# A change to a kernel

A Trainium2 kernel in Tile for eight cores. Each change is traced through the code before it is run; then its result is given, and at the end why.

## The inputs

From the reference program:

~~~python
kernel_name = 'mk_cond_resid_d2_seqx_r8_08b205'
~~~

The reference program's inputs, by name, type and shape, before any split over the cores:

~~~text
x: bfloat16 [128, 32, 256]
cond_2048: bfloat16 [128, 256]
L0_cond_W_emb: bfloat16 [256, 512]
L0_cond_b_emb: bfloat16 [512]
L0_cond_g_norm: bfloat16 [256]
L0_cond_W_qkv: bfloat16 [256, 768]
L0_cond_g_q: bfloat16 [16]
L0_cond_g_k: bfloat16 [16]
L0_cond_W_out: bfloat16 [256, 256]
L1_cond_W_ih: bfloat16 [256, 768]
L1_cond_W_hh: bfloat16 [256, 768]
L1_cond_b_ih: bfloat16 [768]
L1_cond_b_hh: bfloat16 [768]
~~~

## The kernel

This version passes the check below. Lines that stand in the diff are not repeated here, as marked.

~~~python
import concourse.bass as bass
import concourse.tile as tile
from concourse import mybir
from concourse.masks import make_identity
BF = mybir.dt.bfloat16
F32 = mybir.dt.float32
AF = mybir.ActivationFunctionType
OP = mybir.AluOpType
ET = mybir.EngineType
AX = mybir.AxisListType
def input_shard_spec():
    sh = ("core_a", "core_b", "hbm")
    return {"x": (sh, None, None), "cond_2048": (sh, None)}
def kernel(tc, ins, outs):
    nc = tc.nc
    out = outs[0]
    V_, A_, P_, T_ = nc.vector, nc.scalar, nc.gpsimd, nc.tensor
# ... lines 18 to 25 stand in the diff
        wqkv = sb.tile([128, 2, 768], BF, name="wqkv")
        wout = sb.tile([128, 2, 256], BF, name="wout")
        wih = sb.tile([128, 2, 768], BF, name="wih")
        whh = sb.tile([128, 2, 768], BF, name="whh")
        bemb = sb.tile([1, 512], BF, name="bemb")
        gn = sb.tile([1, 256], BF, name="gn")
        gqk = sb.tile([1, 2, 16], BF, name="gqk")
# ... lines 33 to 316 stand in the diff
~~~

## The check

Each version is built for the chip and then run in the instruction-level simulator with its race detector on. The run must end, and the outputs must be finite and agree with the reference within bounds. A version can fail by a data race, a semaphore race, a deadlock, NaN or inf, wrong values, a read of memory that it has not written, or a refusal by the build. The simulator fills memory that was never written with NaN and refuses most reads of bytes that still belong to an earlier tile. Tile gives a tile its slot at its first write; tiles of one tag take their slots in the order in which the code first writes them, while other ready work may be reordered; a deadlock over slots is found when the kernel is built. The race detector takes semaphore waits and drains, with what follows from them, as order. Queue order serves between TensorE's matmuls and transposes, except in the row-tile case below; on another engine it does not order a compute instruction's write after an earlier compute instruction's read, whatever the distance. It also counts as data races, when nothing orders them, two engines on one PSUM bank and 32-partition quadrant, reads included; two matmuls from different row tiles of one tiling mode into one bank and quadrant; and two Pool instructions in which different Q7 cores both read or both write the same 16 partitions, the cores being counted from each operand's start partition. A wait on an engine's compute instruction covers its earlier compute instructions. Most reads of SBUF or PSUM bytes last written under another tensor's name are refused, padding included.

## Change 1, to the kernel above

~~~diff
--- before.py
+++ after.py
@@ -18,8 +18,9 @@
     def row(ap, n):
         return ap.rearrange("(o n) -> o n", o=1)
     def mm(o, l, r, start, stop=True):
-        T_.matmul(o, lhsT=l, rhs=r, start=start, stop=stop, skip_group_check=True)
-    with tc.sbuf_pool(name="sb", bufs=1) as sb:
+        return T_.matmul(o, lhsT=l, rhs=r, start=start, stop=stop, skip_group_check=True)
+    with tc.sbuf_pool(name="sb", bufs=1) as sb, tc.psum_pool(name="ps", bufs=1) as psp:
+        PS = psp.tile([128, 8, 512], F32, name="PS")
         x_sb = sb.tile([128, 4, 256], BF, name="x_sb")
         cond = sb.tile([16, 256], BF, name="cond")
         wemb = sb.tile([128, 2, 512], BF, name="wemb")
@@ -33,284 +34,370 @@
         bias2 = sb.tile([2, 768], BF, name="bias2")
         xin = ins["x"][:, :, :].rearrange("(g j) t c -> g t j c", j=4)
         for g in range(4):
-            nc.sync.dma_start(out=x_sb[32 * g:32 * g + 32], in_=xin[g])
-        nc.scalar.dma_start(out=cond[:], in_=ins["cond_2048"][:, :])
-        nc.scalar.dma_start(out=wemb[:], in_=ins["L0_cond_W_emb"][:, :].rearrange("(k p) n -> p k n", p=128))
-        nc.scalar.dma_start(out=wqkv[:], in_=ins["L0_cond_W_qkv"][:, :].rearrange("(k p) n -> p k n", p=128))
-        nc.gpsimd.dma_start(out=bemb[:], in_=row(ins["L0_cond_b_emb"][:], 512))
-        nc.gpsimd.dma_start(out=gn[:], in_=row(ins["L0_cond_g_norm"][:], 256))
-        nc.gpsimd.dma_start(out=gqk[:, 0], in_=row(ins["L0_cond_g_q"][:], 16))
-        nc.gpsimd.dma_start(out=gqk[:, 1], in_=row(ins["L0_cond_g_k"][:], 16))
-        nc.sync.dma_start(out=wout[:], in_=ins["L0_cond_W_out"][:, :].rearrange("(k p) n -> p k n", p=128))
-        nc.sync.dma_start(out=wih[:], in_=ins["L1_cond_W_ih"][:, :].rearrange("(k p) n -> p k n", p=128))
-        nc.sync.dma_start(out=whh[:], in_=ins["L1_cond_W_hh"][:, :].rearrange("(k p) n -> p k n", p=128))
-        nc.gpsimd.dma_start(out=bias2[0:1, :], in_=row(ins["L1_cond_b_ih"][:], 768))
-        nc.gpsimd.dma_start(out=bias2[1:2, :], in_=row(ins["L1_cond_b_hh"][:], 768))
+            (nc.sync, nc.scalar)[g % 2].dma_start(out=x_sb[32 * g:32 * g + 32], in_=xin[g])
+        nc.sync.dma_start(out=cond[:], in_=ins["cond_2048"][:, :])
+        nc.sync.dma_start(out=wemb[:], in_=ins["L0_cond_W_emb"][:, :].rearrange("(k p) n -> p k n", p=128))
+        nc.sync.dma_start(out=wqkv[:], in_=ins["L0_cond_W_qkv"][:, :].rearrange("(k p) n -> p k n", p=128))
+        P_.dma_start(out=bemb[:], in_=row(ins["L0_cond_b_emb"][:], 512))
+        P_.dma_start(out=gn[:], in_=row(ins["L0_cond_g_norm"][:], 256))
         ident = sb.tile([128, 128], BF, name="ident")
         make_identity(nc, ident[:])
         mask8 = sb.tile([128, 8], BF, name="mask8")
         P_.memset(mask8[:], 1.0)
         P_.affine_select(out=mask8[:], in_=mask8[:], pattern=[[-16, 8]], compare_op=OP.is_ge, fill=0.0, base=0, channel_multiplier=1)
         P_.affine_select(out=mask8[:], in_=mask8[:], pattern=[[16, 8]], compare_op=OP.is_ge, fill=0.0, base=15, channel_multiplier=-1)
-        ones = sb.tile([128, 256], BF, name="ones")
+        P_.dma_start(out=gqk[:, 0], in_=row(ins["L0_cond_g_q"][:], 16))
+        P_.dma_start(out=gqk[:, 1], in_=row(ins["L0_cond_g_k"][:], 16))
+        nc.sync.dma_start(out=wout[:], in_=ins["L0_cond_W_out"][:, :].rearrange("(k p) n -> p k n", p=128))
+        nc.sync.dma_start(out=wih[:], in_=ins["L1_cond_W_ih"][:, :].rearrange("(k p) n -> p k n", p=128))
+        nc.sync.dma_start(out=whh[:], in_=ins["L1_cond_W_hh"][:, :].rearrange("(k p) n -> p k n", p=128))
+        P_.dma_start(out=bias2[0:1, :], in_=row(ins["L1_cond_b_ih"][:], 768))
+        P_.dma_start(out=bias2[1:2, :], in_=row(ins["L1_cond_b_hh"][:], 768))
+        A_.preload_act_table_set("natural_log_exp_and_others")
+        ones = sb.tile([128, 512], BF, name="ones")
         V_.memset(ones[:], 1.0)
+        eps = sb.tile([128, 1], F32, name="eps")
+        V_.memset(eps[:], 1e-6)
         selc = sb.tile([2, 128, 2], BF, name="selc")
         V_.memset(selc[:], 0.5)
         V_.memset(selc[0:1, :, 0], 0.0)
         V_.memset(selc[0:1, :, 1], 1.0)
-        eps = sb.tile([128, 1], F32, name="eps")
-        V_.memset(eps[:], 1e-6)
-        identh = sb.tile([128, 128], BF, name="identh")
-        V_.tensor_scalar_mul(identh[:], ident[:], 0.5)
         bl = sb.tile([128, 4, 32], BF, name="bl")
         V_.memset(bl[:], 0.0)
-        for i in range(4):
-            V_.tensor_copy(bl[:, i, 8 * i:8 * i + 8], mask8[:])
+        qtm = sb.tile([128, 2, 4, 4, 4, 32], BF, name="qtm")
+        P_.memset(qtm[:], 0.0)
+        trz = sb.tile([128, 32, 2], F32, name="trz")
+        P_.memset(trz[:], 0.0)
+        identh = sb.tile([128, 128], BF, name="identh")
         E32 = sb.tile([32, 4, 128], BF, name="E32")
-        V_.tensor_copy(E32[:].rearrange("p i (h d) -> p (i h) d", d=16), ident[0:32, 0:32].unsqueeze(2).to_broadcast([32, 32, 16]))
-        mask4 = sb.tile([128, 4, 32], BF, name="mask4")
-        V_.tensor_copy(mask4[0:64], mask8[0:64, 0:4].unsqueeze(2).to_broadcast([64, 4, 32]))
-        V_.tensor_copy(mask4[64:128], mask8[64:128, 4:8].unsqueeze(2).to_broadcast([64, 4, 32]))
+        mask2 = sb.tile([128, 2, 32], BF, name="mask2")
         mc = sb.tile([128, 2], F32, name="mc")
-        V_.tensor_reduce(mc[:], mask8[:].rearrange("p (a s) -> p s a", s=2), op=OP.add, axis=AX.X)
         idm = sb.tile([128, 2, 128], BF, name="idm")
         wom = sb.tile([128, 2, 2, 256], BF, name="wom")
-        for s in range(2):
-            V_.tensor_scalar_mul(idm[:, s], ident[:], mc[:, s:s + 1])
-            V_.tensor_scalar_mul(wom[:, s], wout[:], mc[:, s:s + 1])
-        qtm = sb.tile([128, 2, 4, 4, 4, 32], BF, name="qtm")
-        P_.memset(qtm[:], 0.0)
         wa = sb.tile([128, 2, 768], BF, name="wa")
         wb = sb.tile([128, 2, 768], BF, name="wb")
         G = sb.tile([128, 2, 16], BF, name="G")
         SH = sb.tile([128, 2, 16], BF, name="SH")
         condT = sb.tile([128, 2, 16], BF, name="condT")
         kcol = sb.tile([128, 1], F32, name="kcol")
+        cols = sb.tile([128, 4], F32, name="cols")
         S = sb.tile([128, 2, 33, 16], BF, name="S")
         Bm = [sb.tile([128, 2, 16], BF, name=f"Bm{i}") for i in range(2)]
         Am = [sb.tile([128, 2, 16], BF, name=f"Am{i}") for i in range(2)]
-        trz = sb.tile([128, 32, 2], F32, name="trz")
-        P_.memset(trz[:], 0.0)
         tz = [sb.tile([128, 32], F32, name=f"tz{i}") for i in range(2)]
         xm = sb.tile([128, 2, 512], BF, name="xm")
+        xms = sb.tile([128, 2, 512], BF, name="xms")
         vt = sb.tile([128, 4, 256], BF, name="vt")
-        kbd = sb.tile([128, 2, 16, 4, 32], BF, name="kbd")
+        kbd = sb.tile([128, 2, 16, 2, 32], BF, name="kbd")
         x2T = sb.tile([128, 2, 32, 16], BF, name="x2T")
-        with tc.psum_pool(name="psA", bufs=1) as ps, tc.sbuf_pool(name="sbA", bufs=2) as sa:
-            pm = ps.tile([128, 512], F32, name="pm")
-            pm2 = pm[:].bitcast(BF) if False else None
+        kqs = sb.tile([128, 4, 512], BF, name="kqs")
+        sq = [sb.tile([128, 512], BF, name=f"sq{i}") for i in range(4)]
+        kh = [sb.tile([128, 512], BF, name=f"kh{i}") for i in range(2)]
+        lnr = [sb.tile([32, 512], F32, name=f"lnr{i}") for i in range(2)]
+        rT = [sb.tile([32, 512], BF, name=f"rT{i}") for i in range(2)]
+        gqx = sb.tile([1, 2, 8, 16], BF, name="gqx")
+        ssq = sb.tile([128, 4], F32, name="ssq")
+        rr = sb.tile([128, 4], F32, name="rr")
+        junk = [sb.tile([128, 256], BF, name=f"junk{i}") for i in range(4)]
+        dg = [sb.tile([128, 128], BF, name=f"dg{i}") for i in range(4)]
+        every = sb.tile([128, 4, 8, 256], BF, name="every")
+        stage = sb.tile([128, 4, 256], BF, name="stage")
+        pm = PS[:, 0]
+        for k in range(2):
+            mm(pm[:, k * 16:k * 16 + 16], cond[:, k * 128:k * 128 + 128], ident[0:16, 0:16], k == 0)
+        V_.tensor_copy(condT[:], pm[:, 0:32].rearrange("p (k b) -> p k b", k=2))
+        for j in range(4):
+            if j % 2 == 0:
+                A_.activation(junk[j][:], x_sb[:, j], AF.Square, accum_out=ssq[:, j:j + 1])
+            else:
+                V_.scalar_tensor_tensor(junk[j][:], x_sb[:, j], 1.0, x_sb[:, j], OP.mult, OP.mult, accum_out=ssq[:, j:j + 1])
+        A_.activation(rr[:], ssq[:], AF.Ln, scale=1.0 / 256, bias=eps[:])
+        A_.activation(rr[:], rr[:], AF.Exp, scale=-0.5)
+        for m in range(2):
+            mm(pm[:, 128 + m:129 + m], gn[:, m * 128:m * 128 + 128], ones[0:1, 0:1], False)
+        for m in range(4):
+            o = pm[:, 64 + m * 16:80 + m * 16]
+            mm(o, bemb[:, m * 128:m * 128 + 128], ones[0:1, 0:16], False)
             for k in range(2):
-                mm(pm[:, k * 16:k * 16 + 16], cond[:, k * 128:k * 128 + 128], ident[0:16, 0:16], k == 0)
-            A_.copy(condT[:], pm[:, 0:32].rearrange("p (k b) -> p k b", k=2))
-            for m in range(4):
-                o = pm[:, 64 + m * 16:80 + m * 16]
-                mm(o, bemb[:, m * 128:m * 128 + 128], ones[0:1, 0:16], False)
+                mm(o, wemb[:, k, m * 128:m * 128 + 128], condT[:, k], False)
+        V_.tensor_copy(cols[:, 0:2], pm[:, 128:130])
+        V_.scalar_tensor_tensor(G[:], pm[:, 64:96].rearrange("p (m b) -> p m b", m=2), 1.0, cols[:, 0:2].unsqueeze(2).to_broadcast([128, 2, 16]), OP.add, OP.mult)
+        V_.tensor_copy(SH[:], pm[:, 96:128].rearrange("p (m b) -> p m b", m=2))
+        bc = lambda a: a.rearrange("p (g j) -> p j g", j=4).unsqueeze(3).to_broadcast([128, 4, 4, 32])
+        tok = lambda a: a.rearrange("p (j g t) -> p j g t", j=4, g=4)
+        for j in range(4):
+            V_.tensor_scalar_mul(dg[j][:], ident[:], rr[:, j:j + 1])
+            for k in range(2):
+                mm(PS[:, 1 + k, j * 128:j * 128 + 128], x_sb[:, j, k * 128:k * 128 + 128], dg[j][:], j == 0)
+        pkq = lambda i: PS[:, 3 + i]
+        for i in range(4):
+            c0 = (256 if i < 2 else 0) + (i % 2) * 128
+            for k in range(2):
+                mm(tok(pkq(i)), wqkv[:, k, c0:c0 + 128], bc(SH[:, k]), k == 0)
+        for k in range(2):
+            V_.tensor_tensor(tok(xm[:, k]), tok(PS[:, 1 + k]), bc(G[:, k]), OP.mult)
+            P_.tensor_tensor(tok(xms[:, k]), tok(xm[:, k]), bc(SH[:, k]), OP.add)
+        for i in range(4):
+            V_.tensor_copy(bl[:, i, 8 * i:8 * i + 8], mask8[:])
+        V_.tensor_copy(E32[:].rearrange("p i (h d) -> p (i h) d", d=16), ident[0:32, 0:32].unsqueeze(2).to_broadcast([32, 32, 16]))
+        V_.tensor_reduce(mc[:], mask8[:].rearrange("p (a s) -> p s a", s=2), op=OP.add, axis=AX.X)
+        V_.tensor_copy(mask2[:], mc[:].unsqueeze(2).to_broadcast([128, 2, 32]))
+        for i in range(4):
+            c0 = (256 if i < 2 else 0) + (i % 2) * 128
+            for k in range(2):
+                mm(pkq(i), wqkv[:, k, c0:c0 + 128], xm[:, k], False)
+        ssb = [PS[:, 7], PS[:, 0]]
+        rbb = [PS[:, 1], PS[:, 7], PS[:, 2], PS[:, 3]]
+        for w in range(2):
+            for i in (2 * w, 2 * w + 1):
+                if w == 0:
+                    A_.copy(kqs[:, i], pkq(i))
+                else:
+                    V_.tensor_copy(kqs[:, i], pkq(i))
+                V_.tensor_tensor(sq[i][:], kqs[:, i], kqs[:, i], OP.mult)
+                mm(ssb[w][0:32, :], bl[:, i], sq[i][:], i % 2 == 0)
+            A_.activation(lnr[w][:], ssb[w][0:32, :], AF.Ln, scale=1.0 / 16, bias=eps[0:32])
+            A_.activation(rT[w][:], lnr[w][:], AF.Exp, scale=-0.5)
+        V_.tensor_copy(gqx[:], gqk[:].unsqueeze(2).to_broadcast([1, 2, 8, 16]))
+        for s in range(2):
+            mm(PS[:, 2, s:s + 1], gqx[:, s].rearrange("o h d -> o (h d)"), ones[0:1, 0:1], s == 0)
+        V_.tensor_copy(cols[:, 2:4], PS[:, 2, 0:2])
+        V_.scalar_tensor_tensor(kcol[:], cols[:, 2:3], 0.25, cols[:, 3:4], OP.mult, OP.mult)
+        for i in range(2):
+            mm(rbb[i], E32[:, i], rT[0][:], True)
+            V_.scalar_tensor_tensor(kh[i][:], kqs[:, i], kcol[:], rbb[i], OP.mult, OP.mult)
+            V_.tensor_tensor(kbd[:, i], kh[i][:].rearrange("p (b k) -> p b k", k=32).unsqueeze(2).to_broadcast([128, 16, 2, 32]), mask2[:].unsqueeze(1).to_broadcast([128, 16, 2, 32]), OP.mult)
+        for i in (2, 3):
+            mm(rbb[i], E32[:, i], rT[1][:], True)
+        def q_mult(c, half):
+            dst = qtm[:, half, c].rearrange("p g j (i t) -> p g (j i) t", t=8)[:, :, 0:16:5, :].rearrange("p g j t -> p j g t")
+            sl = lambda a: tok(a)[:, :, :, c * 8:c * 8 + 8]
+            V_.tensor_tensor(dst, sl(kqs[:, 2 + half]), sl(rbb[2 + half]), OP.mult)
+        for half in range(2):
+            q_mult(0, half)
+        for jj in range(2):
+            pv = PS[:, jj]
+            for j2 in range(2):
+                j = jj * 2 + j2
                 for k in range(2):
-                    mm(o, wemb[:, k, m * 128:m * 128 + 128], condT[:, k], False)
-            for m in range(2):
-                mm(pm[:, 128 + m:129 + m], gn[:, m * 128:m * 128 + 128], ones[0:1, 0:1], False)
-            gqx = sb.tile([1, 2, 8, 16], BF, name="gqx")
-            V_.tensor_copy(gqx[:], gqk[:].unsqueeze(2).to_broadcast([1, 2, 8, 16]))
-            for s in range(2):
-                mm(pm[:, 130 + s:131 + s], gqx[:, s].rearrange("o h d -> o (h d)"), ones[0:1, 0:1], False)
-            cols = sb.tile([128, 4], F32, name="cols")
-            V_.tensor_copy(cols[:], pm[:, 128:132])
-            V_.scalar_tensor_tensor(kcol[:], cols[:, 2:3], 0.25, cols[:, 3:4], OP.mult, OP.mult)
-            V_.scalar_tensor_tensor(G[:], pm[:, 64:96].rearrange("p (m b) -> p m b", m=2), 1.0, cols[:, 0:2].unsqueeze(2).to_broadcast([128, 2, 16]), OP.add, OP.mult)
-            V_.tensor_copy(SH[:], pm[:, 96:128].rearrange("p (m b) -> p m b", m=2))
-            V_.tensor_scalar_mul(S[:, :, 0], condT[:], 2.0)
-            V_.tensor_scalar_mul(Bm[0][:], condT[:], -2.0)
-            ssq = sb.tile([128, 4], F32, name="ssq")
-            rr = sb.tile([128, 4], F32, name="rr")
-            xnT = [ps.tile([128, 512], F32, name=f"xnT{k}") for k in range(2)]
-            for j in range(4):
-                junk = sa.tile([128, 256], BF, name="junk")
-                A_.activation(junk[:], x_sb[:, j], AF.Square, accum_out=ssq[:, j:j + 1])
-            A_.activation(rr[:], ssq[:], AF.Ln, scale=1.0 / 256, bias=eps[:])
-            A_.activation(rr[:], rr[:], AF.Exp, scale=-0.5)
-            for j in range(4):
-                dg = sa.tile([128, 128], BF, name="dg")
-                V_.tensor_scalar_mul(dg[:], ident[:], rr[:, j:j + 1])
-                for k in range(2):
-                    mm(xnT[k][:, j * 128:j * 128 + 128], x_sb[:, j, k * 128:k * 128 + 128], dg[:], j == 0)
-            for k in range(2):
-                xk = xm[:, k].rearrange("p (j g t) -> p j g t", j=4, g=4)
-                bc = lambda a: a.rearrange("p (g j) -> p j g", j=4).unsqueeze(3).to_broadcast([128, 4, 4, 32])
-                V_.tensor_tensor(xk, xnT[k][:].rearrange("p (j g t) -> p j g t", j=4, g=4), bc(G[:, k]), OP.mult)
-                V_.tensor_tensor(xk, xk, bc(SH[:, k]), OP.add)
-            nbank = [ps.tile([128, 512], F32, name=f"nb{i}") for i in range(2)]
-            kqb = [ps.tile([128, 512], F32, name=f"kq{i}") for i in range(2)]
-            pss = pm
-            kqs = sb.tile([128, 4, 512], BF, name="kqs")
-            for i in range(4):
-                pk = kqb[i % 2]
-                c0 = (256 if i < 2 else 0) + (i % 2) * 128
-                for k in range(2):
-                    mm(pk[:], wqkv[:, k, c0:c0 + 128], xm[:, k], k == 0)
-                A_.copy(kqs[:, i], pk[:])
-                sq = sa.tile([128, 512], BF, name="sq")
-                V_.tensor_tensor(sq[:], kqs[:, i], kqs[:, i], OP.mult)
-                mm(pss[0:32, :], bl[:, i], sq[:], i == 0)
-            lnr = sb.tile([32, 512], F32, name="lnr")
-            rT = sb.tile([32, 512], BF, name="rT")
-            A_.activation(lnr[:], pss[0:32, :], AF.Ln, scale=1.0 / 16, bias=eps[0:32])
-            A_.activation(rT[:], lnr[:], AF.Exp, scale=-0.5)
-            for i in range(4):
-                half = i % 2
-                rb = nbank[i % 2]
-                mm(rb[:], E32[:, i], rT[:], True)
-                if i < 2:
-                    kh = sa.tile([128, 512], BF, name="kh")
-                    V_.scalar_tensor_tensor(kh[:], kqs[:, i], kcol[:], rb[:], OP.mult, OP.mult)
-                    V_.tensor_tensor(kbd[:, half], kh[:].rearrange("p (b k) -> p b k", k=32).unsqueeze(2).to_broadcast([128, 16, 4, 32]), mask4[:].unsqueeze(1).to_broadcast([128, 16, 4, 32]), OP.mult)
-                else:
-                    for c in range(4):
-                        dst = qtm[:, half, c].rearrange("p g j (i t) -> p g (j i) t", t=8)[:, :, 0:16:5, :].rearrange("p g j t -> p j g t")
-                        sl = lambda a: a.rearrange("p (j g t) -> p j g t", j=4, g=4)[:, :, :, c * 8:c * 8 + 8]
-                        V_.tensor_tensor(dst, sl(kqs[:, i]), sl(rb[:]), OP.mult)
-            for jj in range(2):
-                pv = nbank[jj]
-                for j2 in range(2):
-                    j = jj * 2 + j2
-                    for k in range(2):
-                        mm(pv[:, j2 * 256:j2 * 256 + 256], xm[:, k, j * 128:j * 128 + 128], wqkv[:, k, 512:768], j2 == 0 and k == 0)
-                A_.copy(vt[:, jj * 2:jj * 2 + 2], pv[:].rearrange("p (j c) -> p j c", j=2))
-        V_.tensor_scalar_mul(wa[:, :, 0:512], whh[:, :, 0:512], 0.25)
-        V_.tensor_scalar_mul(wa[:, :, 512:768], whh[:, :, 512:768], 0.125)
-        V_.tensor_scalar_mul(wb[:, :, 0:512], whh[:, :, 0:512], -0.5)
-        V_.tensor_scalar_mul(wb[:, :, 512:768], whh[:, :, 512:768], -0.25)
-        with tc.psum_pool(name="psB", bufs=1) as ps, tc.sbuf_pool(name="sbB", bufs=2) as sa:
-            for c in range(4):
-                L = ps.tile([128, 2, 512], F32, name="L")
-                for q in range(2):
-                    rows = slice(64 * q, 64 * q + 64)
-                    for half in range(2):
-                        for j in range(4):
+                    mm(pv[:, j2 * 256:j2 * 256 + 256], xms[:, k, j * 128:j * 128 + 128], wqkv[:, k, 512:768], j2 == 0 and k == 0)
+            A_.copy(vt[:, jj * 2:jj * 2 + 2], pv.rearrange("p (j c) -> p j c", j=2))
+        for s in range(2):
+            V_.tensor_scalar_mul(idm[:, s], ident[:], mc[:, s:s + 1])
+            V_.tensor_scalar_mul(wom[:, s], wout[:], mc[:, s:s + 1])
+        pts = [[sb.tile([128, 16, 32], BF, name=f"{n}{i}") for i in range(2)] for n in ("pe", "pt")]
+        oTs = [sb.tile([128, 2, 2, 4, 32], BF, name=f"oT{i}") for i in range(2)]
+        sms = [sb.tile([128, 16], F32, name=f"sm{i}") for i in range(2)]
+        rss = [sb.tile([128, 16], F32, name=f"rs{i}") for i in range(2)]
+        nms = [sb.tile([128, 4, 4], BF, name=f"nm{i}") for i in range(2)]
+        def attention(c):
+            b0 = 4
+            cb = 128 * (c % 2)
+            Lb = PS[:, b0:b0 + 4, cb:cb + 128]
+            pe, pt = pts[0][c % 2], pts[1][c % 2]
+            oT, sm, rs, nm = oTs[c % 2], sms[c % 2], rss[c % 2], nms[c % 2]
+            ops = []
+            def logits(half, jj):
+                for j in (2 * jj, 2 * jj + 1):
+                    for g in range(4):
+                        for r in range(4):
+                            rows = slice(32 * r, 32 * r + 32)
+                            mm(PS[32 * g:32 * g + 32, b0 + r, cb + half * 64:cb + half * 64 + 64], qtm[rows, half, c, g, j],
+                               kbd[rows, half, j * 4 + g].rearrange("p h k -> p (h k)"), half == 0 and j == 0)
+            for half in range(2):
+                for jj in range(2):
+                    ops.append(("P", lambda half=half, jj=jj: logits(half, jj)))
+            def vmax(u):
+                v = Lb[:, 2 * u:2 * u + 2].rearrange("p r (h k) -> p r h k", k=32)
+                V_.tensor_reduce(nm[:, 2 * u:2 * u + 2], v, op=OP.max, axis=AX.X, negate=True)
+            def submax(u):
+                for r in (2 * u, 2 * u + 1):
+                    mm(PS[:, b0 + r, cb:cb + 128].rearrange("p (h k) -> p h k", k=32), ident[:], nm[:, r].unsqueeze(2).to_broadcast([128, 4, 32]), False)
+            def exp(u):
+                A_.activation(pe[:, 8 * u:8 * u + 8].rearrange("p (r h) k -> p r (h k)", r=2), Lb[:, 2 * u:2 * u + 2], AF.Exp)
+            def tr(u):
+                V_.transpose(pt[:, 8 * u:8 * u + 8].rearrange("p h k -> p (h k)"), pe[:, 8 * u:8 * u + 8].rearrange("p h k -> p (h k)"))
+            for u in range(2):
+                ops.append(("D", lambda u=u: vmax(u)))
+                ops.append(("P", lambda u=u: submax(u)))
+                ops.append(("A", lambda u=u: exp(u)))
+            def sums(u):
+                h = slice(8 * u, 8 * u + 8)
+                V_.tensor_reduce(sm[:, h], pe[:, h], op=OP.add, axis=AX.X)
+                V_.reciprocal(rs[:, h], sm[:, h])
+            def norm(u):
+                h = slice(8 * u, 8 * u + 8)
+                P_.tensor_tensor(pe[:, h], pe[:, h], rs[:, h].unsqueeze(2).to_broadcast([128, 8, 32]), OP.mult)
+            for u in range(2):
+                ops.append(("D", lambda u=u: sums(u)))
+                ops.append(("L", lambda u=u: norm(u)))
+                ops.append(("D", lambda u=u: tr(u)))
+            ptv = pt[:].rearrange("p (r f s) x -> p r f s x", r=4, f=2)
+            def av(u):
+                for half in range(2):
+                    for j in range(4):
+                        for r in (2 * u, 2 * u + 1):
+                            h0 = half * 128 + r * 32
                             for g in range(4):
-                                mm(L[32 * g:32 * g + 32, q, half * 128:half * 128 + 128], qtm[rows, half, c, g, j],
-                                   kbd[rows, half, j * 4 + g].rearrange("p h k -> p (h k)"), half == 0 and j == 0)
-                nmax = sa.tile([128, 2, 8], BF, name="nmax")
-                for q in range(2):
-                    V_.tensor_reduce(nmax[:, q], L[:, q, 0:256].rearrange("p (h k) -> p h k", k=32), op=OP.max, axis=AX.X, negate=True)
-                    mm(L[:, q, 0:256].rearrange("p (h k) -> p h k", k=32), ident[:], nmax[:, q].unsqueeze(2).to_broadcast([128, 8, 32]), False)
-                pt = sa.tile([128, 16, 32], BF, name="pt")
-                pe = sa.tile([128, 16, 32], BF, name="pe")
-                for q in range(2):
-                    A_.activation(pe[:, q * 8:q * 8 + 8], L[:, q, 0:256].rearrange("p (h k) -> p h k", k=32), AF.Exp)
-                V_.transpose(pt[:].rearrange("p h k -> p (h k)"), pe[:].rearrange("p h k -> p (h k)"))
-                O = ps.tile([128, 4, 512], F32, name="O")
-                ptv = pt[:].rearrange("p (q f a s) x -> p q f a s x", q=2, f=2, a=2, s=2)
-                for q in range(2):
-                    for hp in range(2):
-                        cg = (q * 2 + hp) * 32
-                        for g in range(4):
-                            rows = slice(32 * g, 32 * g + 32)
-                            mm(O[cg:cg + 32, g, 128:256].rearrange("p (f s x) -> p f s x", f=2, s=2), ones[rows, 0:32], ptv[rows, q, :, hp], True)
-                for half in range(2):
-                    for q in range(2):
-                        for hp in range(2):
-                            cg = (q * 2 + hp) * 32
-                            h0 = half * 128 + (q * 2 + hp) * 32
-                            for j in range(4):
-                                for g in range(4):
-                                    rows = slice(32 * g, 32 * g + 32)
-                                    ov = O[cg:cg + 32, g, 0:128].rearrange("p (f s j t) -> p f s j t", f=2, s=2, j=4)
-                                    mm(ov[:, half, :, j, :], vt[rows, j, h0:h0 + 32], ptv[rows, q, half, hp, :, j * 8:j * 8 + 8], False)
-                sm = sa.tile([128, 4, 128], F32, name="sm")
-                A_.activation(sm[:], O[:, :, 128:256], AF.Ln)
-                A_.activation(sm[:], sm[:], AF.Exp, scale=-1.0)
-                oT = sa.tile([128, 2, 2, 4, 32], BF, name="oT")
-                V_.tensor_tensor(oT[:].rearrange("p f s g x -> p g (f s) x"), O[:, :, 0:128].rearrange("p g (h x) -> p g h x", x=32), sm[:].rearrange("p g (h x) -> p g h x", x=32), OP.mult)
-                X = ps.tile([128, 2, 4, 4, 8], F32, name="X")
+                                rows = slice(32 * g, 32 * g + 32)
+                                ov = PS[32 * r:32 * r + 32, b0 + g, cb:cb + 128].rearrange("p (f s j t) -> p f s j t", f=2, s=2, j=4)
+                                mm(ov[:, half, :, j, :], vt[rows, j, h0:h0 + 32], ptv[rows, r, half, :, j * 8:j * 8 + 8], half == 0 and j == 0)
+            for u in range(2):
+                ops.append(("P", lambda u=u: av(u)))
+            hx = lambda a: a.rearrange("p g (h x) -> p g h x", x=32)
+            oTv = oT[:].rearrange("p f s g x -> p g (f s) x")
+            def evo(u):
+                A_.copy(oTv[:, 2 * u:2 * u + 2], hx(PS[:, b0 + 2 * u:b0 + 2 * u + 2, cb:cb + 128]))
+            for u in range(2):
+                ops.append(("A", lambda u=u: evo(u)))
+            X = PS[:, 6, 256:512].rearrange("p (m g j t) -> p m g j t", m=2, g=4, j=4)
+            def proj_x():
                 for m in range(2):
                     for j in range(4):
                         mm(X[:, m, :, j, :], x_sb[:, j, m * 128:m * 128 + 128], ident[:].rearrange("p (g t) -> p g t", g=4)[:, :, c * 8:c * 8 + 8], m == 0 and j == 0)
+            def proj_o(m):
+                xo = X[:, m].rearrange("p g j t -> p (g j t)")
+                for s in range(2):
+                    mm(xo, idm[:, s], oT[:, m, s].rearrange("p g x -> p (g x)"), False)
+                for half in range(2):
+                    for s in range(2):
+                        mm(xo, wom[:, s, half, m * 128:m * 128 + 128], oT[:, half, s].rearrange("p g x -> p (g x)"), False)
+            ops.append(("P", proj_x))
+            ops.append(("P", lambda: proj_o(0)))
+            ops.append(("P", lambda: proj_o(1)))
+            def evx():
+                A_.copy(x2T[:, :, c * 8:c * 8 + 8, :].rearrange("p m t b -> p m b t"), X.rearrange("p m g j t -> p m (g j) t"))
+            ops.append(("A", evx))
+            return ops
+        atts = [attention(c) for c in range(4)]
+        for e, f in atts[0][:4]:
+            f()
+        for half in range(2):
+            q_mult(1, half)
+        for e, f in atts[0][4:]:
+            f()
+        A_.preload_act_table_set("exp_and_others")
+        V_.tensor_scalar_mul(wb[:, :, 0:512], whh[:, :, 0:512], -0.5)
+        V_.tensor_scalar_mul(wb[:, :, 512:768], whh[:, :, 512:768], -0.25)
+        V_.tensor_scalar_mul(wa[:, :, 0:512], whh[:, :, 0:512], 0.25)
+        V_.tensor_scalar_mul(wa[:, :, 512:768], whh[:, :, 512:768], 0.125)
+        V_.tensor_scalar_mul(S[:, :, 0], condT[:], 2.0)
+        V_.tensor_scalar_mul(Bm[0][:], condT[:], -2.0)
+        V_.tensor_scalar_mul(identh[:], ident[:], 0.5)
+        for c in range(2, 4):
+            for half in range(2):
+                q_mult(c, half)
+        R = [PS[:, 0, 0:256], PS[:, 2, 0:256]]
+        Z = [PS[:, 0, 256:512], PS[:, 2, 256:512]]
+        N = [PS[:, 1], PS[:, 3]]
+        so = PS[:, 7, 256:320]
+        nn = PS[:, 7, 320:352]
+        def warm(n):
+            for _ in range(n):
+                mm(PS[:, 7, 384:512], ident[:], ones[:, 0:128], False)
+        def gi_bias(g, gate):
+            p = g % 2
+            onev = ones[0:2, 0:128].rearrange("p (t b) -> p t b", t=8)
+            for c in range(2):
+                m = slice(gate * 256 + c * 128, gate * 256 + c * 128 + 128)
+                if gate < 2:
+                    Wv = (R, Z)[gate][p].rearrange("p (t c b) -> p t c b", t=8, c=2)
+                    mm(Wv[:, :, c, :], bias2[:, m], onev, gate == 0 and c == 0)
+                else:
+                    Nv = N[p].rearrange("p (t c b s) -> p t c b s", t=8, c=2, s=2)
+                    mm(Nv[:, :, c, :, :].rearrange("p t b s -> p t (b s)"), bias2[:, m], selc[:].rearrange("p (t b) s -> p t (b s)", t=8), c == 0)
+        def gi_main(g, gate):
+            p = g % 2
+            xs = lambda k: x2T[:, k, g * 8:(g + 1) * 8, :]
+            for c in range(2):
+                m = slice(gate * 256 + c * 128, gate * 256 + c * 128 + 128)
+                for k in range(2):
+                    if gate < 2:
+                        o = (R, Z)[gate][p].rearrange("p (t c b) -> p t c b", t=8, c=2)[:, :, c, :]
+                    else:
+                        o = N[p].rearrange("p (t c b s) -> p t c b s", t=8, c=2, s=2)[:, :, c, :, 1]
+                    mm(o, wih[:, k, m], xs(k), False)
+        def hmm(t, gate, W, v):
+            p = (t // 8) % 2
+            tl = t % 8
+            for c in range(2):
+                m = slice(gate * 256 + c * 128, gate * 256 + c * 128 + 128)
+                for k in range(2):
+                    if gate < 2:
+                        mm((R, Z)[gate][p][:, tl * 32 + c * 16:tl * 32 + c * 16 + 16], W[:, k, m], v[:, k, :], False)
+                    else:
+                        mm(N[p][:, tl * 64 + c * 32:tl * 64 + c * 32 + 32].rearrange("p (b s) -> p b s", s=2), W[:, k, m],
+                           v[:, k, :].unsqueeze(2).to_broadcast([128, 16, 2]), False)
+        v3 = lambda a: a.rearrange("p (c b) -> p c b", c=2)
+        with tc.collective(replica_groups=[list(range(8))], shared_outs=[every[:]], sems=4) as cc, \
+                tc.manual_schedule(engines={ET.PE, ET.Activation, ET.DVE}):
+            def out_pe(c):
                 for m in range(2):
-                    xo = X[:, m].rearrange("p g j t -> p (g j t)")
-                    for s in range(2):
-                        mm(xo, idm[:, s], oT[:, m, s].rearrange("p g x -> p (g x)"), False)
-                    for half in range(2):
-                        for s in range(2):
-                            mm(xo, wom[:, s, half, m * 128:m * 128 + 128], oT[:, half, s].rearrange("p g x -> p (g x)"), False)
-                A_.copy(x2T[:, :, c * 8:c * 8 + 8, :].rearrange("p m t b -> p m b t"), X[:].rearrange("p m g j t -> p m (g j) t"))
-        every = sb.tile([128, 4, 8, 256], BF, name="every")
-        stage = sb.tile([128, 4, 256], BF, name="stage")
-        with tc.psum_pool(name="psC", bufs=1) as ps, tc.collective(replica_groups=[list(range(8))], shared_outs=[every[:]], sems=4) as cc:
-            R = [ps.tile([128, 512], F32, name=f"R{i}") for i in range(2)]
-            Z = [ps.tile([128, 512], F32, name=f"Z{i}") for i in range(2)]
-            N = [ps.tile([128, 512], F32, name=f"N{i}") for i in range(2)]
-            act = ps.tile([128, 512], F32, name="act")
-            misc = ps.tile([128, 512], F32, name="misc")
-            so = act[:, 0:64]
-            nn = act[:, 64:96]
-            def gi_ops(g):
-                p = g % 2
-                xs = lambda k: x2T[:, k, g * 8:(g + 1) * 8, :]
-                Rv = R[p][:, 0:256].rearrange("p (t c b) -> p t c b", t=8, c=2)
-                Zv = Z[p][:, 0:256].rearrange("p (t c b) -> p t c b", t=8, c=2)
-                Nv = N[p][:].rearrange("p (t c b s) -> p t c b s", t=8, c=2, s=2)
-                ops = []
-                onev = ones[0:2, 0:128].rearrange("p (t b) -> p t b", t=8)
-                for gate, W in ((0, Rv), (1, Zv)):
-                    for c in range(2):
-                        m = slice(gate * 256 + c * 128, gate * 256 + c * 128 + 128)
-                        o = W[:, :, c, :]
-                        ops.append((o, bias2[:, m], onev, c == 0))
-                        for k in range(2):
-                            ops.append((o, wih[:, k, m], xs(k), False))
-                for c in range(2):
-                    m = slice(512 + c * 128, 512 + c * 128 + 128)
-                    ops.append((Nv[:, :, c, :, :].rearrange("p t b s -> p t (b s)"), bias2[:, m], selc[:].rearrange("p (t b) s -> p t (b s)", t=8), c == 0))
-                    for k in range(2):
-                        ops.append((Nv[:, :, c, :, 1], wih[:, k, m], xs(k), False))
-                return ops
-            def hmm(t, gate, W, v):
-                p = (t // 8) % 2
-                tl = t % 8
-                for c in range(2):
-                    m = slice(gate * 256 + c * 128, gate * 256 + c * 128 + 128)
-                    for k in range(2):
-                        if gate < 2:
-                            mm((R, Z)[gate][p][:, tl * 32 + c * 16:tl * 32 + c * 16 + 16], W[:, k, m], v[:, k, :], False)
-                        else:
-                            mm(N[p][:, tl * 64 + c * 32:tl * 64 + c * 32 + 32].rearrange("p (b s) -> p b s", s=2), W[:, k, m],
-                               v[:, k, :].unsqueeze(2).to_broadcast([128, 16, 2]), False)
-            def emit_out(c):
-                for m in range(2):
-                    o = misc[:, m * 128:m * 128 + 128]
+                    o = PS[:, 5, 256 + m * 128:384 + m * 128]
                     mm(o, x2T[:, m, c * 8:c * 8 + 8, :].rearrange("p t b -> p (t b)"), ident[:], m == 0)
                     mm(o, S[:, m, c * 8 + 1:c * 8 + 9, :].rearrange("p t b -> p (t b)"), identh[:], False)
-                V_.tensor_copy(stage[:, c], misc[:, 0:256])
+            def out_ev(c):
+                A_.copy(stage[:, c], PS[:, 5, 256:512])
+            def out_send(c):
                 cc.remote_dma_broadcast_einops(every[:, c], stage[:, c], remote_sem=cc.sems[c], repeat="R p f -> S p R f")
                 cc.wait_inc(cc.sems[c], 16, acquire=[every[:, c]])
                 for t in range(8):
                     nc.sync.dma_start(out=out[:, c * 8 + t, :].rearrange("(r b) e -> b r e", r=8), in_=every[t * 16:t * 16 + 16, c])
-            for o in gi_ops(0):
-                mm(*o)
-            pend = []
+            for gate in range(3):
+                gi_bias(0, gate)
+            for e, f in atts[1][:4]:
+                f()
+            fill = {}
+            def put(t, *fs):
+                fill.setdefault(t, []).extend(fs)
+            for c in range(1, 4):
+                b = 8 * (c - 1)
+                P = [f for e, f in atts[c] if e == "P"]
+                A = [f for e, f in atts[c] if e == "A"]
+                D = [f for e, f in atts[c] if e == "D"]
+                L = [f for e, f in atts[c] if e == "L"]
+                if c > 1:
+                    put(b - 2, P[0], P[1])
+                    put(b - 1, P[2], P[3], D[0])
+                else:
+                    put(0, D[0])
+                put(b, D[1], P[4], A[0], lambda c=c: gi_bias(c, 0))
+                put(b + 1, P[5], A[1], D[2], L[0], lambda c=c: gi_bias(c, 1), lambda c=c: gi_bias(c, 2))
+                put(b + 2, D[4], L[1], D[3])
+                if c > 1:
+                    put(b + 2, lambda c=c: out_pe(c - 2))
+                    put(b + 3, lambda c=c: out_ev(c - 2))
+                    put(b + 4, lambda c=c: out_send(c - 2))
+                put(b + 3, D[5], P[6])
+                put(b + 4, P[7], A[2], A[3])
+                put(b + 5, P[8], P[9], P[10], A[4])
+                put(b + 6, lambda c=c: gi_main(c, 0))
+                put(b + 7, lambda c=c: gi_main(c, 2), lambda c=c: gi_main(c, 1))
+            put(24, lambda: out_pe(2))
+            put(25, lambda: out_ev(2))
+            put(26, lambda: out_send(2))
             for t in range(32):
                 p = (t // 8) % 2
                 tl = t % 8
-                if tl == 0 and t < 24:
-                    pend = gi_ops(t // 8 + 1)
                 q = t % 2
                 if t > 0:
                     for gate in (0, 1, 2):
                         hmm(t, gate, wa, Am[q])
                 for gate in (0, 1, 2):
+                    if t == 0:
+                        gi_main(0, gate)
                     hmm(t, gate, wb, Bm[q])
-                for o in pend[:3]:
-                    mm(*o)
-                pend = pend[3:]
                 A_.activation(trz[:, :, 1], R[p][:, tl * 32:tl * 32 + 32], AF.Tanh, scale=0.5)
                 A_.activation(tz[q][:], Z[p][:, tl * 32:tl * 32 + 32], AF.Tanh, scale=0.5)
                 V_.tensor_tensor_scan(so, trz[:].rearrange("p a s -> p (a s)"), N[p][:, tl * 64:tl * 64 + 64], 0.0, OP.mult, OP.add)
                 An = Am[1 - q][:]
                 Bn = Bm[1 - q][:]
-                v3 = lambda a: a.rearrange("p (c b) -> p c b", c=2)
                 V_.scalar_tensor_tensor(An, v3(tz[q][:]), 1.0, S[:, :, t], OP.add, OP.mult)
                 A_.activation(nn, so.rearrange("p (a s) -> p a s", s=2)[:, :, 1], AF.Tanh)
                 V_.scalar_tensor_tensor(Bn, v3(tz[q][:]), 1.0, v3(nn), OP.subtract, OP.mult)
                 V_.scalar_tensor_tensor(S[:, :, t + 1], An, 0.5, Bn, OP.mult, OP.subtract)
-                if tl == 7:
-                    emit_out(t // 8)
+                for f in fill.get(t, []):
+                    f()
+            out_pe(3)
+            out_ev(3)
+            out_send(3)
~~~

### Trace

1. The hunks in order.
 - `mm` returns the instruction. One pool holds `PS`, [128, 8, 512] fp32, which replaces psA, psB and psC.
 - Load queues and constants move. New names include `mask2`, `xms`, `sq`, `kh`, `lnr`, `rT`, `dg`, `junk` and `gqx`. `qtm` and `trz` are cleared on Pool.
 - Norm and QKV use banks 0-7 by hand. SH enters q and k through a separate matmul.
 - `attention(c)` uses banks 4-7 at columns `cb`, with X in bank 6 columns 256:512. Normalisation moves to Pool.
 - The recurrence puts R and Z in banks 0/2 and N in banks 1/3. `so` and `nn` sit in bank 7, output in bank 5 columns 256:512.
 - Chunks 1-3 are spread over `fill` inside `manual_schedule`.

2. Space. `PS` is 8 x 2 KiB = 16 KiB per partition, exactly PSUM, and no other PSUM tile exists. The large SBUF names are `every` (16 KiB) and `qtm` (8 KiB), and the total stays far below 200 KiB.

3. Prologue flags, bank 0. Does a later group lose its bits? Only `k == 0` of the cond transposes starts. The others (columns 128:130, 64:128) pass False, so they overwrite on clear bits and then accumulate. No second start falls in bank 0 before `cols`, `G` and `SH` are read.

4. SH split. `mm(tok(pkq(i)), ..., bc(SH[:, k]), k == 0)` starts banks 3-6. The later `mm(pkq(i), ..., xm[:, k], False)` adds. In between, only banks 1 and 2 receive starts, so the bits survive. V uses `xms` = xm + SH, written by Pool from SBUF only. The projection is the old one split linearly.

5. Norm of q and k. For w=0, i=0 starts bank 7 and i=1 adds; rows 0:16 hold sums and rows 16:32 hold zeros. Does Ln of zero appear? The bias is eps, so those rows give about 1000, finite, and `E32` multiplies them by 0. For w=1 bank 0 behaves the same with rows 16:32. `rbb` reuses banks 1, 7, 2, 3 after their earlier contents are copied.

6. New operands. Each VectorE instruction has at most one PSUM tensor input: `kqs` with `rbb`, G with `PS`. Pool touches no PSUM. `scalar_tensor_tensor(..., accum_out=ssq)` is new for odd j; x times x summed is what the ScalarE Square form gives. The fp32 accumulator is legal by the printed lines; the Trainium skill does not say which operation this instruction folds with. That remains a residue.

7. Row tiles. Logits use rows 32r and write bank 4+r; av uses rows 32g and writes bank 4+g. Each bank therefore sees one 32-row tile: bank 4 rows 0, bank 7 rows 96. Does `rbb[1]`, K=32 at row 0 in bank 7, meet rows 96? `kh[1]` reads bank 7 between them on VectorE, so a wait stands there. Submax, X and out use K=128, another tiling mode.

8. Attention layout. `mask2[p, s]` selects head parity, so logits columns are (half, s, k) in bank r. `pe` index is 4r+2half+s, matching `ptv` "(r f s)". av takes two heads of 32 `vt` columns; the wrong parity is removed by `idm` and `wom`. Each (g, r) starts at half 0, j 0. j=1..3 add zero-padded rows, and half 1 overwrites on clear bits.

9. Softmax order. Lists: D = vmax0, vmax1, sums0, tr0, sums1, tr1; L = norm0, norm1. For c=1 (b=0): t=0 runs D0, D1, submax0, exp0. t=1 runs submax1, exp1, sums0, norm0. t=2 runs sums1, norm1, tr0. t=3 runs tr1, av0; t=4 av1 and evo; t=5 X and evx. Every reader follows its writer, and Tile sets the Pool-to-VectorE waits.

10. Can a start clear an open group in banks 4-7? For c=2 (b=8): logits at t=6, 7, submax at t=8, 9. X of chunk 1 closes at t=5. `out_pe(0)` starts bank 5 at t=10, after submax1, and completes in one run. av starts at t=11. X starts at t=13, before logits of chunk 3 at t=14. No partial sum loses its bits. Outside the manual block, as far as the language text goes, TensorE pairs in one bank keep queue order.

11. Recurrence. Bank 2 starts by `gi_bias(1, 0)` at t=0; Z's bias lands at t=1 on clear bits. `gi_main(1)` at t=6, 7 is before t=8. For c=2, bank 0 restarts after step 8, when steps 0-7 have finished with it; main at 14, 15. For c=3, bank 2 restarts after step 16. At t=0 `gi_main(0, gate)` precedes the `wb` products. `Am[1]` is written at t=0 and read at t=1.

12. Bank sharing across engines: `so`/`nn` in bank 7 beside logits and av, and X in bank 6 beside exp. The Trainium skill makes bank × quadrant overlap between engines an error. All are one tensor `PS`, so Tile serialises every same-bank pair between engines. The waits follow one program order, so no cycle forms among the three manual engines.

13. Output. `out_pe(0)` at t=10 reads S 1..8; `out_pe(2)` at 24 reads S 17..24; chunk 3 follows the loop. `stage[:, c]`, `every[:, c]` and `cc.sems[c]` are distinct per chunk, each waited once to 16. Could a collective wait on Pool hold up `norm`? The chunk 0 wait needs only chunk 0 sends, which every core reaches from t=12 without later Pool work, so no cross-core cycle.

14. First writes. `qtm` and `trz` are cleared whole before partial writes; `kbd`, `x2T`, `xms`, `pe` and `pt` are written whole. q chunks 1-3 are written before their logits. Both table preloads name sets holding the functions that follow.

15. Forecast: no fault follows from the printed lines. The riskiest access is logits starts in banks shared with X, output and `so`; the schedule of step 10 and the one-tensor bank tracking of step 12 close it. The residue is the new `accum_out` form and unseen scheduling behaviour.

Verdict before the run: it passes the check (chance of passing: 76 in 100).

### Result

The version passed the check.

## Why change 1 passed

A near version read memory that it had not written, or went out of bounds:

~~~text
concourse.bass_interp.WorkerFailure: Worker process crashed during simulation: 1 (exit code 1), 2 (exit code 1), 3 (exit code 1), 4 (exit code 1), 5 (exit code 1), 6 (exit code 1), 7 (exit code 1), 8 (exit code 1)
Worker 1 raised RuntimeError: Attempt to read data for sbuf tensor S_165 (id: 38) accessed memory that's partially uninitialized
(The other workers' errors are in this exception's `raised`, and on stderr.)
~~~

From that version to this one:

~~~diff
--- before.py
+++ after.py
@@ -364,10 +364,17 @@
                 put(b, D[1], P[4], A[0], lambda c=c: gi_bias(c, 0))
                 put(b + 1, P[5], A[1], D[2], L[0], lambda c=c: gi_bias(c, 1), lambda c=c: gi_bias(c, 2))
-                put(b + 2, D[4], L[1], D[3], lambda c=c: out_pe(c - 1))
-                put(b + 3, D[5], P[6], lambda c=c: out_ev(c - 1), lambda c=c: out_send(c - 1))
+                put(b + 2, D[4], L[1], D[3])
+                if c > 1:
+                    put(b + 2, lambda c=c: out_pe(c - 2))
+                    put(b + 3, lambda c=c: out_ev(c - 2))
+                    put(b + 4, lambda c=c: out_send(c - 2))
+                put(b + 3, D[5], P[6])
                 put(b + 4, P[7], A[2], A[3])
                 put(b + 5, P[8], P[9], P[10], A[4])
                 put(b + 6, lambda c=c: gi_main(c, 0))
                 put(b + 7, lambda c=c: gi_main(c, 2), lambda c=c: gi_main(c, 1))
+            put(24, lambda: out_pe(2))
+            put(25, lambda: out_ev(2))
+            put(26, lambda: out_send(2))
             for t in range(32):
                 p = (t // 8) % 2
~~~

The place most easily broken is the moment when a finished chunk is projected out inside the recurrence. `out_pe(c)` reads `S[:, m, c * 8 + 1:c * 8 + 9, :]`, and each step writes only `S[:, :, t + 1]`, with `fill.get(t, [])` run after that write. In this version `put(b + 2, lambda c=c: out_pe(c - 2))` runs only for c > 1. So chunk 0 goes out at t=10, when S 1..8 were complete after step 7. Chunk 1 goes at t=18, with S 9..16 complete after step 15. Chunk 2 goes at t=24, with S 17..24 complete after step 23. Chunk 3 follows the loop.

The near version put `out_pe(c - 1)` at b + 2. At t=2 chunk 0 would read S 1..8 while only S 1..3 were written. Its message names `S_165` and "partially uninitialized", which fits that read. The same too-early read was placed for chunks 1 and 2, at t=10 and t=18.

No dependency can help a read issued, in program order, before its writer. The rule that decides is the check's own, on reads of memory never written; the message states it for S.

On a chip. No chip run of this version is shown, and a pass in the simulator leaves that open.

The trace in hindsight. The forecast was right. Step 13 decided it: "`out_pe(0)` at t=10 reads S 1..8" and "`out_pe(2)` at 24 reads S 17..24" both recount correctly, and chunk 1 at t=18 reads S 9..16.

Step 4 is false in one place: "In between, only banks 1 and 2 receive starts". The starts in banks 1 and 2 come in the `dg` loop, before the `SH` matmuls; between those and the `xm` matmuls no start is issued.

Step 1 is false on names: of those it calls new, only `mask2` and `xms` are. The old kernel already had `sq`, `kh`, `lnr`, `rT`, `dg`, `junk` and `gqx`, and it already cleared `qtm` and `trz` on Pool.

Step 13's doubt about a Pool wait is moot as far as `cc.wait_inc` goes: by default it holds no engine, and uses of `every[:, c]` wait.

The pass settles, in the simulator, the `accum_out` doubt of step 6. Step 14's claim on the preloaded sets was partly a guess.

To carry over. When work is moved into the steps of an unrolled recurrence, compare the last index each moved read needs with the last index written by the step that issues it.
